# A change to a kernel

A Trainium2 kernel in Tile for eight cores. Each change is traced through the code before it is run; then its result is given, and at the end why.

## The reference

~~~python
import numpy as np
import jax
import jax.numpy as jnp
def _softmax(x, axis=-1):
    return jax.nn.softmax(x, axis=axis)
def _gelu(x):
    return jax.nn.gelu(x, approximate=True)
def _silu(x):
    return jax.nn.silu(x)
def _sigmoid(x):
    return jax.nn.sigmoid(x)
def _layernorm(x, axis=-1, eps=1e-05):
    m = jnp.mean(x, axis=axis, keepdims=True)
    v = jnp.var(x, axis=axis, keepdims=True)
    return (x - m) / jnp.sqrt(v + eps)
def _scatter_add(tgt, idx, src, axis=0):
    return tgt.at[idx].add(src)
def _segment_sum(src, seg, n):
    return jax.ops.segment_sum(src, seg, n)
kernel_name = 'mk_xattn_ffn_d1_seqx_r4_3297f5'
def setup_float32(seed: int=0):
    np.random.seed(seed)
    _w = jnp.asarray
    def _rec_inputs():
        import jax
        import jax.numpy as jnp
        _rk = jax.random.key(0)
        x = 7.22e-05 + 1 * jax.random.normal(jax.random.fold_in(_rk, 1), (32, 256, 256), jnp.float32)
        _lenS = 256 - jax.random.randint(jax.random.fold_in(_rk, 7), (32,), 0, max(1, 256 // 4) + 1, jnp.int32)
        _lenS2 = 77 - jax.random.randint(jax.random.fold_in(_rk, 8), (32,), 0, max(1, 77 // 4) + 1, jnp.int32)
        _ctx_1024P = jax.random.normal(jax.random.fold_in(_rk, 11), (32, 16, 256), jnp.float32)
        _ctx_1024c = jax.random.dirichlet(jax.random.fold_in(_rk, 511), 0.3 * jnp.ones((16,), jnp.float32), (32, 77))
        _ctx_1024t = jnp.einsum('bsk,bkd->bsd', _ctx_1024c, _ctx_1024P)
        _ctx_1024t = _ctx_1024t * jax.lax.rsqrt(jnp.mean(jnp.square(_ctx_1024t)) + 1e-12) * 0.953939
        ctx_1024 = 4.13588e-05 + 0.999923 * (_ctx_1024t + 0.3 * jax.random.normal(jax.random.fold_in(_rk, 611), (32, 77, 256), jnp.float32))
        return (x, ctx_1024)
    x, ctx_1024 = _rec_inputs()
    def _L0_xattn_setup():
        import jax, jax.numpy as jnp
        import numpy as np
        B, T, D, H = (4, 512, 256, 8)
        HD = D // H
        def _heads(t):
            b, t_, _ = t.shape
            return t.reshape(b, t_, H, HD).transpose(0, 2, 1, 3)
        key = jax.random.key(0)
        ks = jax.random.split(key, 10)
        s = 1.0 / np.sqrt(D)
        return {'x': jax.random.normal(ks[0], (B, T, D), jnp.float32), 'y': jax.random.normal(ks[1], (B, T, D), jnp.float32), 'Wq': jax.random.normal(ks[2], (D, D), jnp.float32) * s, 'bq': jnp.zeros((D,), jnp.float32), 'Wk': jax.random.normal(ks[3], (D, D), jnp.float32) * s, 'bk': jnp.zeros((D,), jnp.float32), 'Wv': jax.random.normal(ks[4], (D, D), jnp.float32) * s, 'bv': jnp.zeros((D,), jnp.float32), 'Wo': jax.random.normal(ks[5], (D, D), jnp.float32) * s, 'bo': jnp.zeros((D,), jnp.float32)}
    _L0_xattn_all = _L0_xattn_setup()
    _L0_xattn_in = {k: v for k, v in _L0_xattn_all.items() if k in ('Wq', 'bq', 'Wk', 'bk', 'Wv', 'bv', 'Wo', 'bo')}
    del _L0_xattn_all
    def _L0_ffn_setup():
        import jax, jax.numpy as jnp
        import numpy as np
        D_IN, D_HID = (256, 1024)
        def _ternary(key, shape):
            return jax.random.randint(key, shape, -1, 2).astype(jnp.float32)
        def _tlin(x, w, s):
            return jnp.einsum('bsi,oi->bso', x, w) * s
        key = jax.random.key(0)
        ks = jax.random.split(key, 12)
        inv = lambda fan: 1.0 / np.sqrt(fan).astype(np.float32)
        return {'x': jax.random.normal(ks[0], (4, 512, D_IN), dtype=jnp.float32), 'w1_w': _ternary(ks[1], (D_HID, D_IN)), 'w1_s': jax.random.uniform(ks[2], (D_HID,), dtype=jnp.float32) * inv(D_IN), 'w2_w': _ternary(ks[3], (D_HID, D_IN)), 'w2_s': jax.random.uniform(ks[4], (D_HID,), dtype=jnp.float32) * inv(D_IN), 'h1_w': _ternary(ks[5], (D_HID, D_HID)), 'h1_s': jax.random.uniform(ks[6], (D_HID,), dtype=jnp.float32) * inv(D_HID), 'h2_w': _ternary(ks[7], (D_HID, D_HID)), 'h2_s': jax.random.uniform(ks[8], (D_HID,), dtype=jnp.float32) * inv(D_HID), 'w3_w': _ternary(ks[9], (D_IN, D_HID)), 'w3_s': jax.random.uniform(ks[10], (D_IN,), dtype=jnp.float32) * inv(D_HID)}
    _L0_ffn_all = _L0_ffn_setup()
    _L0_ffn_in = {k: v for k, v in _L0_ffn_all.items() if k in ('w1_w', 'w1_s', 'w2_w', 'w2_s', 'h1_w', 'h1_s', 'h2_w', 'h2_s', 'w3_w', 'w3_s')}
    del _L0_ffn_all
    return {'x': x, 'ctx_1024': ctx_1024, 'L0_xattn_Wq': _L0_xattn_in['Wq'], 'L0_xattn_bq': _L0_xattn_in['bq'], 'L0_xattn_Wk': _L0_xattn_in['Wk'], 'L0_xattn_bk': _L0_xattn_in['bk'], 'L0_xattn_Wv': _L0_xattn_in['Wv'], 'L0_xattn_bv': _L0_xattn_in['bv'], 'L0_xattn_Wo': _L0_xattn_in['Wo'], 'L0_xattn_bo': _L0_xattn_in['bo'], 'L0_ffn_w1_w': _L0_ffn_in['w1_w'], 'L0_ffn_w1_s': _L0_ffn_in['w1_s'], 'L0_ffn_w2_w': _L0_ffn_in['w2_w'], 'L0_ffn_w2_s': _L0_ffn_in['w2_s'], 'L0_ffn_h1_w': _L0_ffn_in['h1_w'], 'L0_ffn_h1_s': _L0_ffn_in['h1_s'], 'L0_ffn_h2_w': _L0_ffn_in['h2_w'], 'L0_ffn_h2_s': _L0_ffn_in['h2_s'], 'L0_ffn_w3_w': _L0_ffn_in['w3_w'], 'L0_ffn_w3_s': _L0_ffn_in['w3_s']}
def reference_float32(x, ctx_1024, L0_xattn_Wq, L0_xattn_bq, L0_xattn_Wk, L0_xattn_bk, L0_xattn_Wv, L0_xattn_bv, L0_xattn_Wo, L0_xattn_bo, L0_ffn_w1_w, L0_ffn_w1_s, L0_ffn_w2_w, L0_ffn_w2_s, L0_ffn_h1_w, L0_ffn_h1_s, L0_ffn_h2_w, L0_ffn_h2_s, L0_ffn_w3_w, L0_ffn_w3_s):
    import jax
    import jax.numpy as jnp
    def _L0_xattn_ref(x, y, Wq, bq, Wk, bk, Wv, bv, Wo, bo):
        import jax, jax.numpy as jnp
        import numpy as np
        B, T, D, H = (4, 512, 256, 8)
        HD = D // H
        def _heads(t):
            b, t_, _ = t.shape
            return t.reshape(b, t_, H, HD).transpose(0, 2, 1, 3)
        Tq, Tk = (x.shape[1], y.shape[1])
        q = _heads(x @ Wq.T + bq)
        k = _heads(y @ Wk.T + bk)
        v = _heads(y @ Wv.T + bv)
        scale = 1.0 / np.sqrt(HD)
        logits = jnp.einsum('bhqd,bhkd->bhqk', q, k) * scale
        causal = jnp.triu(jnp.full((Tq, Tk), -jnp.inf, jnp.float32), k=1)
        logits = logits + causal
        attn = jax.nn.softmax(logits, axis=-1)
        ctx = jnp.einsum('bhqk,bhkd->bhqd', attn, v)
        ctx = ctx.transpose(0, 2, 1, 3).reshape(x.shape[0], Tq, D)
        out = ctx @ Wo.T + bo
        return out
    def _L0_ffn_ref(x, w1_w, w1_s, w2_w, w2_s, h1_w, h1_s, h2_w, h2_s, w3_w, w3_s):
        import jax, jax.numpy as jnp
        import numpy as np
        D_IN, D_HID = (256, 1024)
        def _ternary(key, shape):
            return jax.random.randint(key, shape, -1, 2).astype(jnp.float32)
        def _tlin(x, w, s):
            return jnp.einsum('bsi,oi->bso', x, w) * s
        h = jax.nn.silu(_tlin(x, w1_w, w1_s)) * _tlin(x, w2_w, w2_s)
        h = jax.nn.gelu(_tlin(h, h1_w, h1_s), approximate=False)
        h = jax.nn.gelu(_tlin(h, h2_w, h2_s), approximate=False)
        return _tlin(h, w3_w, w3_s)
    x = x + _L0_xattn_ref(_layernorm(x, axis=-1), ctx_1024, L0_xattn_Wq, L0_xattn_bq, L0_xattn_Wk, L0_xattn_bk, L0_xattn_Wv, L0_xattn_bv, L0_xattn_Wo, L0_xattn_bo)
    x = x + _L0_ffn_ref(_layernorm(x, axis=-1), L0_ffn_w1_w, L0_ffn_w1_s, L0_ffn_w2_w, L0_ffn_w2_s, L0_ffn_h1_w, L0_ffn_h1_s, L0_ffn_h2_w, L0_ffn_h2_s, L0_ffn_w3_w, L0_ffn_w3_s)
    return x
_drawn_inputs = setup_float32
def setup_float32(seed=0):
    import zlib
    import numpy as np
    out = dict(_drawn_inputs(seed))
    spreads = {'L0_xattn_bq': (0.0, 0.1),
     'L0_xattn_bk': (0.0, 0.1),
     'L0_xattn_bv': (0.0, 0.1),
     'L0_xattn_bo': (0.0, 0.1)}
    factors = {}
    for name, (base, spread) in spreads.items():
        noise = np.random.default_rng([zlib.crc32(name.encode()), seed]).standard_normal(out[name].shape)
        drawn = base * np.exp(spread * noise) if base else spread * noise
        out[name] = jnp.asarray(drawn.astype(out[name].dtype))
    for name, factor in factors.items():
        out[name] = (out[name] * factor).astype(out[name].dtype)
    return out
def setup_inputs():
    return {k: jnp.asarray(v).astype(jnp.bfloat16) for k, v in setup_float32(0).items()}
def reference(**inputs):
    out = reference_float32(**{k: v.astype(jnp.float32) for k, v in inputs.items()})
    return jax.tree.map(lambda v: v.astype(jnp.bfloat16), out)
~~~

## The kernel

This version passes the check below. Lines that stand in the diff are not repeated here, as marked.

~~~python
from concourse import mybir
import concourse.bass as bass
AF = mybir.ActivationFunctionType
# ... lines 4 to 15 stand in the diff
def input_shard_spec():
    return {
        "x": (ALL, None, None),
        "ctx_1024": (ALL, None, None),
        "L0_ffn_w1_w": (ALL, None),
        "L0_ffn_w1_s": (ALL,),
        "L0_ffn_w2_w": (ALL, None),
        "L0_ffn_w2_s": (ALL,),
        "L0_ffn_h1_w": (ALL, None),
        "L0_ffn_h1_s": (ALL,),
        "L0_ffn_h2_w": (ALL, None),
# ... lines 27 to 265 stand in the diff
                    nc.tensor.transpose(ps[:, k], ws[:, o + k * P:o + (k + 1) * P], ident[:])
                mt = cp.tile([P, nblk, P], BF, name=f"mine{pi}")
                (nc.vector.tensor_copy if pi % 2 else nc.scalar.copy)(out=mt[:], in_=ps[:])
                inc = coll.remote_dma_broadcast_einops(dst[:], mt[:], remote_sem=coll.sems[pi], repeat="R p k f -> S p R k f")
                mine.append((pi, inc, dst))
            ps = psf.tile([P, 256], BF, name="pw3", tag="f")
            for t in range(2):
                nc.tensor.transpose(ps[:, t * P:(t + 1) * P], w3s[:, t], ident[:])
            mt = cp.tile([P, 256], BF, name="mine3")
            nc.vector.tensor_copy(out=mt[:], in_=ps[:])
            inc = coll.remote_dma_broadcast_einops(w3a[:], mt[:], remote_sem=coll.sems[3], repeat="R p f -> S p R f")
# ... lines 277 to 287 stand in the diff
~~~

## The check

Each version is built for the chip and then run in the instruction-level simulator with its race detector on. The run must end, and the outputs must be finite and agree with the reference within bounds. A version can fail by a data race, a semaphore race, a deadlock, NaN or inf, wrong values, a read of memory that it has not written, or a refusal by the build. The simulator fills memory that was never written with NaN and refuses most reads of bytes that still belong to an earlier tile. Tile gives a tile its slot at its first write; tiles of one tag take their slots in the order in which the code first writes them, while other ready work may be reordered; a deadlock over slots is found when the kernel is built. The race detector takes semaphore waits and drains, with what follows from them, as order. Queue order serves between TensorE's matmuls and transposes, except in the row-tile case below; on another engine it does not order a compute instruction's write after an earlier compute instruction's read, whatever the distance. It also counts as data races, when nothing orders them, two engines on one PSUM bank and 32-partition quadrant, reads included; two matmuls from different row tiles of one tiling mode into one bank and quadrant; and two Pool instructions in which different Q7 cores both read or both write the same 16 partitions, the cores being counted from each operand's start partition. A wait on an engine's compute instruction covers its earlier compute instructions. Most reads of SBUF or PSUM bytes last written under another tensor's name are refused, padding included.

## Change 1, to the kernel above

~~~diff
--- before.py
+++ after.py
@@ -4,12 +4,16 @@
 ALU = mybir.AluOpType
 BF = mybir.dt.bfloat16
 F32 = mybir.dt.float32
+I32 = mybir.dt.int32
 AX = mybir.AxisListType
 ALL = ("core_a", "core_b", "hbm")
 P = 128
 NB = 4
 TK = 77
+KM = 64
+KR = TK - KM
 H = 8
+NR = H * KR
 NEG = -1.0e30
 EPS = 1e-5
 SCALE = 32.0 ** -0.5
@@ -27,239 +31,344 @@
         "L0_ffn_h2_s": (ALL,),
         "L0_ffn_w3_w": (None, ALL),
     }
+def _merge(main, side, ratio):
+    acc = 0.0
+    for _ in main:
+        acc += ratio
+        while acc >= 1.0 and side is not None:
+            acc -= 1.0
+            if next(side, "end") == "end":
+                side = None
+    if side is not None:
+        for _ in side:
+            pass
 def kernel(tc, ins, outs):
     nc = tc.nc
     out = outs[0]
     x_in = ins["x"]
     ctx_in = ins["ctx_1024"]
+    NT = 2 * NB
     with (
         tc.sbuf_pool(name="const", bufs=1) as cp,
         tc.sbuf_pool(name="work", bufs=2) as wp,
         tc.psum_pool(name="psf", bufs=4) as psf,
-        tc.psum_pool(name="pss", bufs=1) as pss,
+        tc.psum_pool(name="pss", bufs=2) as pss,
         tc.psum_pool(name="pst", bufs=2) as pst,
     ):
+        nc.scalar.preload_act_table_set("natural_log_exp_and_others")
         xs = cp.tile([P, NB, 2, 256], BF, name="xs")
         cx = cp.tile([TK, NB, 256], BF, name="cx")
-        wn = {}
-        nc.sync.dma_start(out=xs[:, 0], in_=x_in[0].rearrange("(t p) d -> p t d", p=P))
-        nc.scalar.dma_start(out=cx[:], in_=ctx_in.rearrange("b k d -> k b d"))
-        for i, n in enumerate(("Wq", "Wk", "Wv", "Wo")):
-            wn[n] = cp.tile([P, 2, 256], BF, name="n_" + n)
-            (nc.sync if i % 2 == 0 else nc.scalar).dma_start(
-                out=wn[n][:], in_=ins["L0_xattn_" + n].rearrange("(t p) d -> p t d", p=P))
-        bq = cp.tile([P, 2], BF, name="bq")
-        bk = cp.tile([P, 2], BF, name="bk")
-        nc.sync.dma_start(out=bq[:], in_=ins["L0_xattn_bq"].rearrange("(t p) -> p t", p=P))
-        nc.scalar.dma_start(out=bk[:], in_=ins["L0_xattn_bk"].rearrange("(t p) -> p t", p=P))
-        bv = cp.tile([TK, 256], BF, name="bv")
+        wn = {n: cp.tile([P, 2, 256], BF, name="n_" + n) for n in ("Wq", "Wk", "Wv", "Wo")}
+        bias = cp.tile([P, 3, 2], BF, name="bias")
         bo = cp.tile([P, 256], BF, name="bo")
-        nc.gpsimd.dma_start(out=bv[:], in_=ins["L0_xattn_bv"][:].partition_broadcast(TK))
-        nc.gpsimd.dma_start(out=bo[:], in_=ins["L0_xattn_bo"][:].partition_broadcast(P))
+        sc = cp.tile([P, 6], BF, name="sc")
         wnat = cp.tile([P, 2560], BF, name="wnat")
         w3nat = cp.tile([P, 2, P], BF, name="w3nat")
-        sc = cp.tile([P, 6], BF, name="sc")
         offs = {"w1": (0, 256), "w2": (256, 256), "h1": (512, 1024), "h2": (1536, 1024)}
+        def ldx(e, b):
+            e.dma_start(out=xs[:, b], in_=x_in[b].rearrange("(t p) d -> p t d", p=P))
+        def ldw(e, n):
+            e.dma_start(out=wn[n][:], in_=ins["L0_xattn_" + n].rearrange("(t p) d -> p t d", p=P))
+        def ldf(e, n):
+            o, w = offs[n]
+            e.dma_start(out=wnat[:, o:o + w], in_=ins[f"L0_ffn_{n}_w"][:])
+        ldx(nc.sync, 0)
+        ldw(nc.scalar, "Wk")
+        nc.sync.dma_start(out=cx[:], in_=ctx_in.rearrange("b k d -> k b d"))
+        ldw(nc.scalar, "Wq")
+        for i, n in enumerate(("bk", "bq", "bv")):
+            nc.gpsimd.dma_start(out=bias[:, i], in_=ins["L0_xattn_" + n].rearrange("(t p) -> p t", p=P))
+        ldw(nc.sync, "Wv")
+        ldw(nc.scalar, "Wo")
+        ldf(nc.sync, "w1")
+        ldf(nc.scalar, "w2")
         for i, n in enumerate(("w1", "w2", "h1", "h2")):
-            o, w = offs[n]
-            e = nc.sync if i % 2 == 0 else nc.scalar
-            e.dma_start(out=wnat[:, o:o + w], in_=ins[f"L0_ffn_{n}_w"][:])
-            e.dma_start(out=sc[:, i:i + 1], in_=ins[f"L0_ffn_{n}_s"].rearrange("(p o) -> p o", o=1))
+            (nc.sync if i % 2 == 0 else nc.scalar).dma_start(
+                out=sc[:, i:i + 1], in_=ins[f"L0_ffn_{n}_s"].rearrange("(p o) -> p o", o=1))
+        nc.sync.dma_start(out=bo[:], in_=ins["L0_xattn_bo"][:].partition_broadcast(P))
+        ldf(nc.sync, "h1")
+        ldf(nc.scalar, "h2")
         nc.sync.dma_start(out=w3nat[:], in_=ins["L0_ffn_w3_w"].rearrange("(t p) i -> p t i", p=P))
         nc.scalar.dma_start(out=sc[:, 4:6], in_=ins["L0_ffn_w3_s"].rearrange("(t p) -> p t", p=P))
         for b in range(1, NB):
-            nc.sync.dma_start(out=xs[:, b], in_=x_in[b].rearrange("(t p) d -> p t d", p=P))
-        ident = cp.tile([P, P], BF, name="ident")
-        nc.gpsimd.memset(ident[:], 1.0)
-        nc.gpsimd.affine_select(out=ident[:], in_=ident[:], pattern=[[-1, P]], compare_op=ALU.is_equal,
-                                fill=0.0, base=0, channel_multiplier=1)
-        mask = cp.tile([P, TK], F32, name="mask")
-        nc.gpsimd.memset(mask[:], 0.0)
-        nc.gpsimd.affine_select(out=mask[:], in_=mask[:], pattern=[[-1, TK]], compare_op=ALU.is_ge,
-                                fill=NEG, base=0, channel_multiplier=1)
-        kblk = cp.tile([P, 2, NB, 4, TK], BF, name="kblk")
-        nc.gpsimd.memset(kblk[:], 0.0)
-        vext = cp.tile([TK, NB, H, 33], BF, name="vext")
-        nc.gpsimd.memset(vext[:, :, :, 32:33], 1.0)
-        scf = cp.tile([P, 6], F32, name="scf")
-        bqf = cp.tile([P, 2], F32, name="bqf")
-        bkf = cp.tile([P, 2], F32, name="bkf")
-        nc.vector.tensor_copy(out=bqf[:], in_=bq[:])
-        nc.vector.tensor_copy(out=bkf[:], in_=bk[:])
-        nc.vector.tensor_copy(out=scf[:], in_=sc[:])
+            ldx(nc.sync, b)
         w12a = cp.tile([P, 8, 4, P], BF, name="w12a")
         h1a = cp.tile([P, 8, 8, P], BF, name="h1a")
         h2a = cp.tile([P, 8, 8, P], BF, name="h2a")
         w3a = cp.tile([P, 8, 256], BF, name="w3a")
-        oall = cp.tile([P, 8, NB, 2, 256], BF, name="oall")
-        I32 = mybir.dt.int32
-        def layernorm(dst, src, n=2):
-            st = wp.tile([P, n, 6], F32, name="st", bufs=4)
-            mv = wp.tile([P, n, 2], F32, name="mv", bufs=4)
-            for t in range(n):
-                nc.vector.bn_stats(out=st[:, t], in_=src[:, t])
+        oall = cp.tile([P, NT, 8, 256], BF, name="oall")
+        groups = [list(range(8))]
+        TG = [(0,), (1,), (2, 3), (4, 5), (6,), (7,)]
+        coll_cm = tc.collective(replica_groups=groups, shared_outs=[w12a[:], h1a[:], h2a[:], w3a[:], oall[:]],
+                                sems=4 + len(TG))
+        coll = coll_cm.__enter__()
+        ident = cp.tile([P, P], BF, name="ident")
+        nc.vector.memset(ident[:], 1.0)
+        nc.gpsimd.affine_select(out=ident[:], in_=ident[:], pattern=[[-1, P]], compare_op=ALU.is_equal,
+                                fill=0.0, base=0, channel_multiplier=1)
+        kblk = cp.tile([P, 2, NB, 4, TK], BF, name="kblk")
+        nc.vector.memset(kblk[:], 0.0)
+        mask = cp.tile([P, TK], F32, name="mask")
+        nc.vector.memset(mask[:], 0.0)
+        nc.gpsimd.affine_select(out=mask[:], in_=mask[:], pattern=[[-1, TK]], compare_op=ALU.is_ge,
+                                fill=NEG, base=0, channel_multiplier=1)
+        vm = cp.tile([P, NB, 4, 2, 33], BF, name="vm")
+        nc.gpsimd.memset(vm[:], 0.0)
+        nc.gpsimd.memset(vm[0:KM, :, :, 0, 32:33], 1.0)
+        nc.gpsimd.memset(vm[KM:P, :, :, 1, 32:33], 1.0)
+        bm = cp.tile([NR, H, 33], BF, name="bm")
+        nc.gpsimd.memset(bm[:], 1.0)
+        nc.gpsimd.affine_select(out=bm[:], in_=bm[:], pattern=[[-KR, H], [0, 33]], compare_op=ALU.is_ge,
+                                fill=0.0, base=0, channel_multiplier=1)
+        nc.gpsimd.affine_select(out=bm[:], in_=bm[:], pattern=[[KR, H], [0, 33]], compare_op=ALU.is_ge,
+                                fill=0.0, base=KR - 1, channel_multiplier=-1)
+        vr = cp.tile([NR, NB, H, 33], BF, name="vr")
+        for b in range(NB):
+            nc.gpsimd.tensor_copy(out=vr[:, b], in_=bm[:])
+        epst = cp.tile([P, 1], F32, name="epst")
+        nc.vector.memset(epst[:], EPS)
+        biasf = cp.tile([P, 3, 2], F32, name="biasf")
+        nc.vector.tensor_copy(out=biasf[:], in_=bias[:])
+        def ln_stats(srcs, act):
+            n = len(srcs)
+            st = wp.tile([P, 2, 6], F32, name="st", bufs=4)
+            mv = wp.tile([P, 2, 2], F32, name="mv", bufs=4)
+            for t, s_ in enumerate(srcs):
+                nc.vector.bn_stats(out=st[:, t], in_=s_)
                 nc.vector.bn_aggr(out=mv[:, t], in_=st[:, t])
-            v = wp.tile([P, n], F32, name="v", bufs=4)
-            s = wp.tile([P, n], I32, name="s", bufs=4)
-            y = wp.tile([P, n], I32, name="y", bufs=4)
-            a = wp.tile([P, n], F32, name="a", bufs=4)
-            yf = y[:].bitcast(F32)
-            nc.vector.tensor_scalar(out=v[:], in0=mv[:, :, 1], scalar1=EPS, scalar2=None, op0=ALU.add)
-            nc.vector.tensor_scalar(out=s[:], in0=v[:].bitcast(I32), scalar1=1, scalar2=None,
-                                    op0=ALU.logical_shift_right)
-            nc.vector.tensor_scalar(out=y[:], in0=s[:], scalar1=-1.0, scalar2=1597463007.0,
-                                    op0=ALU.mult, op1=ALU.add)
-            for _ in range(3):
-                nc.vector.scalar_tensor_tensor(out=a[:], in0=yf, scalar=-0.5, in1=yf, op0=ALU.mult, op1=ALU.mult)
-                nc.vector.tensor_tensor(out=a[:], in0=a[:], in1=v[:], op=ALU.mult)
-                nc.vector.scalar_tensor_tensor(out=yf, in0=a[:], scalar=1.5, in1=yf, op0=ALU.add, op1=ALU.mult)
-            for t in range(n):
-                nc.vector.tensor_scalar(out=dst[:, t], in0=src[:, t], scalar1=mv[:, t, 0:1], scalar2=yf[:, t:t + 1],
-                                        op0=ALU.subtract, op1=ALU.mult)
-        def transpose_in(dst, src):
-            ps = pst.tile([P, 2, 256], BF, name="pT", tag="t")
-            for t in range(2):
-                for k in range(2):
-                    nc.tensor.transpose(ps[:, k, t * P:(t + 1) * P], src[:, t, k * P:(k + 1) * P], ident[:])
-            nc.vector.tensor_copy(out=dst, in_=ps[:])
-        wT = {}
-        for n in ("Wq", "Wk", "Wv", "Wo"):
-            wT[n] = cp.tile([P, 2, 256], BF, name="t_" + n)
-            ps = pst.tile([P, 2, 256], BF, name="pT", tag="t")
+            y = wp.tile([P, 2], I32, name="y", bufs=4)
+            yf = y[:, 0:n].bitcast(F32)
+            a = wp.tile([P, 2], F32, name="a", bufs=4)[:, 0:n]
+            if act:
+                nc.scalar.activation(out=a, in_=mv[:, 0:n, 1], func=AF.Ln, bias=epst[:])
+                nc.scalar.activation(out=yf, in_=a, func=AF.Exp, scale=-0.5)
+            else:
+                v = wp.tile([P, 2], F32, name="v", bufs=4)[:, 0:n]
+                s = wp.tile([P, 2], I32, name="s", bufs=4)[:, 0:n]
+                nc.vector.tensor_scalar(out=v, in0=mv[:, 0:n, 1], scalar1=EPS, scalar2=None, op0=ALU.add)
+                nc.vector.tensor_scalar(out=s, in0=v.bitcast(I32), scalar1=1, scalar2=None,
+                                        op0=ALU.logical_shift_right)
+                nc.vector.tensor_scalar(out=y[:, 0:n], in0=s, scalar1=-1.0, scalar2=1597463007.0,
+                                        op0=ALU.mult, op1=ALU.add)
+                for _ in range(3):
+                    nc.vector.scalar_tensor_tensor(out=a, in0=yf, scalar=-0.5, in1=yf, op0=ALU.mult, op1=ALU.mult)
+                    nc.vector.tensor_tensor(out=a, in0=a, in1=v, op=ALU.mult)
+                    nc.vector.scalar_tensor_tensor(out=yf, in0=a, scalar=1.5, in1=yf, op0=ALU.add, op1=ALU.mult)
+            return mv, yf
+        def ln_apply(dst, src, mv, yf, t):
+            nc.vector.tensor_scalar(out=dst, in0=src, scalar1=mv[:, t, 0:1], scalar2=yf[:, t:t + 1],
+                                    op0=ALU.subtract, op1=ALU.mult)
+        def transp2(dst, src, eng):
+            ps = pst.tile([P, 2, P], BF, name="pT", tag="t")
+            for k in range(2):
+                nc.tensor.transpose(ps[:, k], src[:, k * P:(k + 1) * P], ident[:])
+            if eng is nc.scalar:
+                nc.scalar.copy(out=dst, in_=ps[:])
+            else:
+                nc.vector.tensor_copy(out=dst, in_=ps[:])
+        wT = {n: cp.tile([P, 2, 256], BF, name="t_" + n) for n in wn}
+        def wtrans(n):
+            ps = psf.tile([P, 2, 256], BF, name="pWT", tag="f")
             for t in range(2):
                 for k in range(2):
                     nc.tensor.transpose(ps[:, k, t * P:(t + 1) * P], wn[n][:, t, k * P:(k + 1) * P], ident[:])
             nc.scalar.copy(out=wT[n][:], in_=ps[:])
         cT = cp.tile([P, 2, NB, TK], BF, name="cT")
-        pc = pst.tile([P, 2, NB, 80], BF, name="pc", tag="t")
-        for b in range(NB):
+        cTm = cp.tile([P, 2, NB, 2, KM], BF, name="cTm")
+        cTr = cp.tile([P, 2, NB, H, KR], BF, name="cTr")
+        def ctx_T(bs):
+            n = len(bs)
+            pc = psf.tile([P, 2, NB, 80], BF, name="pc", tag="f")
+            for i, b in enumerate(bs):
+                for k in range(2):
+                    nc.tensor.transpose(pc[:, k, i, 0:TK], cx[:, b, k * P:(k + 1) * P], ident[0:TK, 0:TK])
+            nc.vector.tensor_copy(out=cT[:, :, bs[0]:bs[0] + n], in_=pc[:, :, 0:n, 0:TK])
+            e = nc.vector if bs[0] == 0 else nc.gpsimd
+            for b in bs:
+                e.tensor_copy(out=cTm[:, :, b], in_=cT[:, :, b, 0:KM].unsqueeze(2).to_broadcast([P, 2, 2, KM]))
+                e.tensor_copy(out=cTr[:, :, b], in_=cT[:, :, b, KM:TK].unsqueeze(2).to_broadcast([P, 2, H, KR]))
+        def kproj(bs):
+            b0, n = bs[0], len(bs)
+            for m in range(2):
+                pk = psf.tile([P, NB, TK], F32, name="pk", tag="f")
+                for k in range(2):
+                    nc.tensor.matmul(pk[:, 0:n], wT["Wk"][:, k, m * P:(m + 1) * P], cT[:, k, b0:b0 + n],
+                                     start=k == 0, stop=k == 1)
+                for j in range(4):
+                    r = slice(32 * j, 32 * j + 32)
+                    if j % 2:
+                        nc.scalar.activation(out=kblk[r, m, b0:b0 + n, j, :], in_=pk[r, 0:n], func=AF.Identity,
+                                             bias=biasf[r, 0, m:m + 1])
+                    else:
+                        nc.vector.tensor_scalar(out=kblk[r, m, b0:b0 + n, j, :], in0=pk[r, 0:n],
+                                                scalar1=biasf[r, 0, m:m + 1], scalar2=None, op0=ALU.add)
+        def vproj(b):
+            pv = psf.tile([P, 2, 256], F32, name="pv", tag="f")
             for k in range(2):
-                nc.tensor.transpose(pc[:, k, b, 0:TK], cx[:, b, k * P:(k + 1) * P], ident[0:TK, 0:TK])
-        nc.vector.tensor_copy(out=cT[:], in_=pc[:, :, :, 0:TK])
-        for m in range(2):
-            pk = pst.tile([P, NB, TK], F32, name="pk", tag="t")
+                nc.tensor.matmul(pv[:, 0], cTm[:, k, b].rearrange("p i k -> p (i k)"),
+                                 wT["Wv"][:, k], start=k == 0, stop=k == 1)
             for k in range(2):
-                nc.tensor.matmul(pk[:], wT["Wk"][:, k, m * P:(m + 1) * P], cT[:, k],
+                nc.tensor.matmul(pv[0:NR, 1], cTr[:, k, b].rearrange("p h k -> p (h k)"),
+                                 wT["Wv"][:, k], start=k == 0, stop=k == 1)
+            pm = pv[:, 0].rearrange("p (c i d) -> p c i d", i=2, d=32)
+            nc.vector.tensor_copy(out=vm[0:KM, b, :, 0, 0:32], in_=pm[0:KM, :, 0])
+            nc.vector.tensor_copy(out=vm[KM:P, b, :, 1, 0:32], in_=pm[KM:P, :, 1])
+            nc.vector.tensor_tensor(out=vr[:, b, :, 0:32], in0=pv[0:NR, 1].rearrange("p (h d) -> p h d", d=32),
+                                    in1=bm[:, :, 0:32], op=ALU.mult)
+        cvec = cp.tile([P, 256], F32, name="cvec")
+        def cvec_proj():
+            ps = psf.tile([P, 256], F32, name="pcv", tag="f")
+            for k in range(2):
+                nc.tensor.matmul(ps[:], bias[:, 2, k:k + 1].to_broadcast([P, P]), wT["Wo"][:, k],
                                  start=k == 0, stop=k == 1)
-            for j in range(4):
-                nc.vector.tensor_scalar(
-                    out=kblk[32 * j:32 * j + 32, m, :, j, :], in0=pk[32 * j:32 * j + 32],
-                    scalar1=bkf[32 * j:32 * j + 32, m:m + 1], scalar2=None, op0=ALU.add)
-        for b in range(NB):
-            pv = pst.tile([TK, 256], F32, name="pv", tag="t")
-            for k in range(2):
-                nc.tensor.matmul(pv[:], cT[:, k, b], wT["Wv"][:, k], start=k == 0, stop=k == 1)
-            nc.vector.tensor_tensor(
-                out=vext[:, b, :, 0:32], in0=pv[:].rearrange("p (h d) -> p h d", d=32),
-                in1=bv[:].rearrange("p (h d) -> p h d", d=32), op=ALU.add)
+            nc.vector.tensor_tensor(out=cvec[:], in0=ps[:], in1=bo[:], op=ALU.add)
         x1s = {}
         xT1s = {}
-        def attention(b):
-            xb = wp.tile([P, 2, 256], F32, name="xb")
-            for t in range(2):
-                nc.gpsimd.tensor_tensor(out=xb[:, t], in0=xs[:, b, t], in1=bo[:], op=ALU.add)
-            xh = wp.tile([P, 2, 256], BF, name="xh")
-            layernorm(xh, xs[:, b])
-            xT = wp.tile([P, 2, 256], BF, name="xT")
-            transpose_in(xT[:], xh)
-            qT = wp.tile([P, 2, 256], BF, name="qT")
-            for m in range(2):
-                pq = pst.tile([P, 256], F32, name="pq", tag="t")
-                for k in range(2):
-                    nc.tensor.matmul(pq[:], wT["Wq"][:, k, m * P:(m + 1) * P], xT[:, k], start=k == 0, stop=k == 1)
-                nc.vector.tensor_scalar(out=qT[:, m], in0=pq[:], scalar1=bqf[:, m:m + 1], scalar2=None, op0=ALU.add)
-            x1 = wp.tile([P, 2, 256], F32, name="x1", bufs=3)
-            x1s[b] = x1
-            xh1 = wp.tile([P, 2, 256], BF, name="xh1")
-            for t in range(2):
-                S = pss.tile([P, 2, 512], F32, name="S")
+        def attention(ts, act):
+            b = ts[0] // 2
+            n = len(ts)
+            srcs = [xs[:, b, t % 2] for t in ts]
+            mv, yf = ln_stats(srcs, act)
+            xh = wp.tile([P, 2, 256], BF, name="xh", bufs=3)
+            for i in range(n):
+                ln_apply(xh[:, i], srcs[i], mv, yf, i)
+            yield
+            xT = [None] * n
+            qT = [None] * n
+            for i in range(n):
+                xT[i] = wp.tile([P, 2, P], BF, name="xT", bufs=4)
+                transp2(xT[i][:], xh[:, i], nc.vector)
+                yield
+            for i in range(n):
+                pq = pst.tile([P, 2, P], F32, name="pq", tag="t")
                 for m in range(2):
-                    nc.tensor.matmul(S[:, m, 0:4 * TK], qT[:, m, t * P:(t + 1) * P],
-                                     kblk[:, m, b].rearrange("p j k -> p (j k)"), start=True, stop=True)
-                Sv = S[:, :, 0:4 * TK].rearrange("p m (j k) -> p m j k", k=TK)
-                if t == 0:
-                    mb = mask[:].unsqueeze(1).unsqueeze(1).to_broadcast([P, 2, 4, TK])
-                    nc.vector.tensor_tensor(out=Sv, in0=Sv, in1=mb, op=ALU.add)
-                mx = wp.tile([P, 2, 4, 1], F32, name="mx")
-                nc.vector.tensor_reduce(out=mx[:].rearrange("p m j o -> p m (j o)"), in_=Sv, axis=AX.X, op=ALU.max)
-                Sm = wp.tile([P, 2, 4, TK], BF, name="Sm")
-                nc.vector.tensor_tensor(out=Sm[:], in0=Sv, in1=mx[:].to_broadcast([P, 2, 4, TK]), op=ALU.subtract)
-                Pm = wp.tile([P, H, TK], BF, name="Pm")
-                nc.scalar.activation(out=Pm[:].rearrange("p h k -> p (h k)"),
-                                     in_=Sm[:].rearrange("p m j k -> p (m j k)"), func=AF.Exp, scale=SCALE)
-                pP = pst.tile([TK, H, P], BF, name="pP", tag="t")
-                for h in range(H):
-                    nc.tensor.transpose(pP[:, h], Pm[:, h], ident[:])
-                PT = wp.tile([TK, H, P], BF, name="PT")
-                nc.scalar.copy(out=PT[:], in_=pP[:])
+                    for k in range(2):
+                        nc.tensor.matmul(pq[:, m], wT["Wq"][:, k, m * P:(m + 1) * P], xT[i][:, k],
+                                         start=k == 0, stop=k == 1)
+                qT[i] = wp.tile([P, 2, P], BF, name="qT", bufs=4)
+                nc.vector.tensor_tensor(out=qT[i][:], in0=pq[:], in1=biasf[:, 1].unsqueeze(2).to_broadcast([P, 2, P]),
+                                        op=ALU.add)
+                yield
+            Pm = [wp.tile([P, H, KM], BF, name="Pm", bufs=4) for i in range(n)]
+            Pr = [wp.tile([P, H, KR], BF, name="Pr", bufs=4) for i in range(n)]
+            for i in range(n):
+                Sm = wp.tile([P, H, TK], BF, name="Sm", bufs=3)
+                for m in range(2):
+                    S = pss.tile([P, 4, TK], F32, name="S")
+                    nc.tensor.matmul(S[:], qT[i][:, m], kblk[:, m, b], start=True, stop=True)
+                    if ts[i] % 2 == 0:
+                        nc.vector.tensor_tensor(out=S[:], in0=S[:], in1=mask[:].unsqueeze(1).to_broadcast([P, 4, TK]),
+                                                op=ALU.add)
+                    mx = wp.tile([P, 4, 1], F32, name="mx", bufs=4)
+                    nc.vector.tensor_reduce(out=mx[:, :, 0], in_=S[:], axis=AX.X, op=ALU.max)
+                    hs = slice(4 * m, 4 * m + 4)
+                    nc.vector.tensor_tensor(out=Sm[:, hs], in0=S[:], in1=mx[:].to_broadcast([P, 4, TK]), op=ALU.subtract)
+                    nc.scalar.activation(out=Pm[i][:, hs], in_=Sm[:, hs, 0:KM], func=AF.Exp, scale=SCALE)
+                    yield
+                nc.scalar.activation(out=Pr[i][:], in_=Sm[:, :, KM:TK], func=AF.Exp, scale=SCALE)
+            x1 = wp.tile([P, 2, 256], F32, name="x1", bufs=4)
+            for i in range(n):
+                xb = wp.tile([P, 256], F32, name="xb", bufs=4)
+                nc.gpsimd.tensor_tensor(out=xb[:], in0=srcs[i], in1=cvec[:], op=ALU.add)
+                pP = pst.tile([P, 5, P], BF, name="pP", tag="t")
+                for c in range(4):
+                    nc.tensor.transpose(pP[:, c], Pm[i][:, 2 * c:2 * c + 2].rearrange("p h k -> p (h k)"), ident[:])
+                nc.tensor.transpose(pP[0:NR, 4], Pr[i][:].rearrange("p h k -> p (h k)"), ident[:])
+                PT = wp.tile([P, 5, P], BF, name="PT", bufs=3)
+                nc.scalar.copy(out=PT[:, 0:4], in_=pP[:, 0:4])
+                nc.vector.tensor_copy(out=PT[0:NR, 4], in_=pP[0:NR, 4])
+                yield
                 pO = pst.tile([P, H, 33], F32, name="pO", tag="t")
-                for h in range(H):
-                    nc.tensor.matmul(pO[:, h], PT[:, h], vext[:, b, h], start=True, stop=True)
-                rz = wp.tile([P, H, 1], F32, name="rz")
+                for c in range(4):
+                    nc.tensor.matmul(pO[:, 2 * c:2 * c + 2], PT[:, c], vm[:, b, c], start=True, stop=False,
+                                     skip_group_check=True)
+                nc.tensor.matmul(pO[:], PT[0:NR, 4], vr[:, b], start=False, stop=True, skip_group_check=True)
+                rz = wp.tile([P, H, 1], F32, name="rz", bufs=3)
                 nc.vector.reciprocal(out=rz[:], in_=pO[:, :, 32:33])
-                O = wp.tile([P, H, 32], BF, name="O")
+                O = wp.tile([P, H, 32], BF, name="O", bufs=3)
                 nc.vector.tensor_tensor(out=O[:], in0=pO[:, :, 0:32], in1=rz[:].to_broadcast([P, H, 32]), op=ALU.mult)
-                pOT = pst.tile([P, 2, P], BF, name="pOT", tag="t")
-                Of = O[:].rearrange("p h d -> p (h d)")
-                for k in range(2):
-                    nc.tensor.transpose(pOT[:, k], Of[:, k * P:(k + 1) * P], ident[:])
-                OT = wp.tile([P, 2, P], BF, name="OT")
-                nc.scalar.copy(out=OT[:], in_=pOT[:])
+                yield
+                OT = wp.tile([P, 2, P], BF, name="OT", bufs=3)
+                transp2(OT[:], O[:].rearrange("p h d -> p (h d)"), nc.scalar)
+                yield
                 py = pst.tile([P, 256], F32, name="py", tag="t")
                 for k in range(2):
                     nc.tensor.matmul(py[:], OT[:, k], wT["Wo"][:, k], start=k == 0, stop=k == 1)
-                nc.vector.tensor_tensor(out=x1[:, t], in0=py[:], in1=xb[:, t], op=ALU.add)
-            layernorm(xh1, x1)
-            xT1 = wp.tile([P, 2, 256], BF, name="xT1")
-            xT1s[b] = xT1
-            transpose_in(xT1[:], xh1)
-        def ffn(b, coll, recv):
-            xT1 = xT1s[b]
-            x1 = x1s[b]
-            hT = wp.tile([P, 8, 256], BF, name="hT")
-            for mp in range(4):
-                p1 = psf.tile([P, 2, 256], F32, name="p1", tag="f")
-                p2 = psf.tile([P, 2, 256], F32, name="p2", tag="f")
+                nc.vector.tensor_tensor(out=x1[:, i], in0=py[:], in1=xb[:], op=ALU.add)
+                yield
+            mv, yf = ln_stats([x1[:, i] for i in range(n)], act)
+            xh1 = wp.tile([P, 2, 256], BF, name="xh1", bufs=3)
+            xT1 = wp.tile([P, 2, n * P], BF, name=f"xT1_{n}", bufs=3)
+            for i in range(n):
+                ln_apply(xh1[:, i], x1[:, i], mv, yf, i)
+                transp2(xT1[:, :, i * P:(i + 1) * P], xh1[:, i], nc.vector)
+                yield
+            x1s[ts] = x1
+            xT1s[ts] = xT1
+        sem_i = [4]
+        def ffn(ts):
+            n = len(ts)
+            N = n * P
+            G = 4 // n
+            xT1 = xT1s[ts]
+            x1 = x1s[ts]
+            hT = wp.tile([P, 8, N], BF, name="hT", tag="hg", bufs=5)
+            for mp in range(8 // G):
+                p1 = psf.tile([P, G, N], F32, name="p1", tag="f")
+                p2 = psf.tile([P, G, N], F32, name="p2", tag="f")
                 for pp, w0 in ((p1, 0), (p2, 2)):
-                    for i in range(2):
+                    for i in range(G):
                         for k in range(2):
-                            nc.tensor.matmul(pp[:, i], w12a[:, 2 * mp + i, w0 + k], xT1[:, k], start=k == 0, stop=k == 1)
-                sl = wp.tile([P, 2, 256], BF, name="sl")
-                nc.scalar.activation(out=sl[:], in_=p1[:], func=AF.Silu)
-                nc.vector.tensor_tensor(out=hT[:, 2 * mp:2 * mp + 2], in0=sl[:], in1=p2[:], op=ALU.mult)
+                            nc.tensor.matmul(pp[:, i], w12a[:, G * mp + i, w0 + k], xT1[:, k], start=k == 0, stop=k == 1)
+                ms = slice(G * mp, G * mp + G)
+                th = wp.tile([P, G, N], BF, name="th", tag="th", bufs=3)
+                nc.scalar.activation(out=th[:], in_=p1[:], func=AF.Tanh, scale=0.5)
+                u = wp.tile([P, G, N], F32, name="u", tag="u", bufs=3)
+                nc.vector.scalar_tensor_tensor(out=u[:], in0=th[:], scalar=1.0, in1=p1[:], op0=ALU.add, op1=ALU.mult)
+                nc.vector.tensor_tensor(out=hT[:, ms], in0=u[:], in1=p2[:], op=ALU.mult)
+                yield
             cur = hT
             for nm, wa in (("g1", h1a), ("g2", h2a)):
-                g = wp.tile([P, 8, 256], BF, name=nm)
-                for mp in range(4):
-                    p1 = psf.tile([P, 2, 256], F32, name="p1", tag="f")
-                    for i in range(2):
+                g = wp.tile([P, 8, N], BF, name="g", tag="hg", bufs=5)
+                for mp in range(8 // G):
+                    p1 = psf.tile([P, G, N], F32, name="p1", tag="f")
+                    for i in range(G):
                         for k in range(8):
-                            nc.tensor.matmul(p1[:, i], wa[:, 2 * mp + i, k], cur[:, k], start=k == 0, stop=k == 7)
-                    nc.scalar.activation(out=g[:, 2 * mp:2 * mp + 2], in_=p1[:], func=AF.Gelu)
+                            nc.tensor.matmul(p1[:, i], wa[:, G * mp + i, k], cur[:, k], start=k == 0, stop=k == 7)
+                        if i % G == G // 2 - 1:
+                            yield
+                    nc.scalar.activation(out=g[:, G * mp:G * mp + G], in_=p1[:], func=AF.Gelu)
+                    yield
                 cur = g
-            ob = wp.tile([P, 2, 256], BF, name="ob")
+            ob = wp.tile([P, n, 256], BF, name=f"ob{n}")
             p3 = psf.tile([P, 2, 256], F32, name="p3", tag="f")
-            for t in range(2):
+            for t in range(n):
                 for k in range(8):
                     nc.tensor.matmul(p3[:, t], cur[:, k, t * P:(t + 1) * P], w3a[:, k], start=k == 0, stop=k == 7)
-            nc.vector.tensor_tensor(out=ob[:], in0=p3[:], in1=x1[:], op=ALU.add)
-            inc = coll.remote_dma_broadcast_einops(oall[:, :, b], ob[:], remote_sem=recv, repeat="R p t f -> S p R t f")
-            coll.wait_inc(recv, inc, acquire=[oall[:, :, b]])
-            ov = out.rearrange("(r b) (t p) d -> b t p r d", b=NB, p=P)
-            for t in range(2):
-                (nc.sync if t == 0 else nc.scalar).dma_start(out=ov[b, t], in_=oall[:, :, b, t])
-        groups = [list(range(8))]
-        with tc.collective(replica_groups=groups, shared_outs=[w12a[:], h1a[:], h2a[:], w3a[:], oall[:]], sems=8) as coll:
-            ws = cp.tile([P, 2560], BF, name="ws")
+                yield
+            nc.vector.tensor_tensor(out=ob[:], in0=p3[:, 0:n], in1=x1[:, 0:n], op=ALU.add)
+            recv = coll.sems[sem_i[0]]
+            sem_i[0] += 1
+            dst = oall[:, ts[0]:ts[0] + n]
+            inc = coll.remote_dma_broadcast_einops(dst, ob[:], remote_sem=recv, repeat="R p t f -> S p t R f")
+            coll.wait_inc(recv, inc, acquire=[dst])
+            ov = out.rearrange("(r q) t d -> r q t d", r=8).rearrange("r q (t p) d -> (q t) p r d", p=P)
+            for t in ts:
+                (nc.sync if t % 2 == 0 else nc.scalar).dma_start(out=ov[t], in_=oall[:, t])
+        scf = cp.tile([P, 6], F32, name="scf")
+        ws = cp.tile([P, 2560], BF, name="ws")
+        w3s = cp.tile([P, 2, P], BF, name="w3s")
+        mine = []
+        def wprep():
+            nc.gpsimd.tensor_copy(out=scf[:], in_=sc[:])
+            nc.gpsimd.tensor_scalar(out=scf[:, 1:2], in0=scf[:, 1:2], scalar1=0.5, scalar2=None, op0=ALU.mult)
             for i, n in enumerate(("w1", "w2", "h1", "h2")):
                 o, w = offs[n]
-                nc.vector.tensor_scalar(out=ws[:, o:o + w], in0=wnat[:, o:o + w], scalar1=scf[:, i:i + 1],
+                nc.gpsimd.tensor_scalar(out=ws[:, o:o + w], in0=wnat[:, o:o + w], scalar1=scf[:, i:i + 1],
                                         scalar2=None, op0=ALU.mult)
-            w3s = cp.tile([P, 2, P], BF, name="w3s")
             for t in range(2):
-                nc.vector.tensor_scalar(out=w3s[:, t], in0=w3nat[:, t], scalar1=scf[:, 4 + t:5 + t],
+                nc.gpsimd.tensor_scalar(out=w3s[:, t], in0=w3nat[:, t], scalar1=scf[:, 4 + t:5 + t],
                                         scalar2=None, op0=ALU.mult)
-            mine = []
             for pi, (o, nblk, dst) in enumerate(((0, 4, w12a), (512, 8, h1a), (1536, 8, h2a))):
                 ps = psf.tile([P, nblk, P], BF, name=f"pw{pi}", tag="f")
                 for k in range(nblk):
@@ -277,11 +386,39 @@
             mine.append((3, inc, w3a))
             for pi, inc, dst in mine:
                 coll.wait_inc(coll.sems[pi], inc, acquire=[dst[:]])
-            attention(0)
-            attention(1)
-            ffn(0, coll, coll.sems[4])
-            attention(2)
-            ffn(1, coll, coll.sems[5])
-            attention(3)
-            ffn(2, coll, coll.sems[6])
-            ffn(3, coll, coll.sems[7])
+        def run(g):
+            for _ in g:
+                pass
+        def chain(*gs):
+            for g in gs:
+                yield from g
+        def kv(bs):
+            ctx_T(bs)
+            yield
+            kproj(bs)
+            yield
+            for b in bs:
+                vproj(b)
+                yield
+        a0 = attention((1,), True)
+        next(a0)
+        wtrans("Wk")
+        ctx_T([0])
+        wtrans("Wq")
+        kproj([0])
+        next(a0)
+        wtrans("Wv")
+        wtrans("Wo")
+        cvec_proj()
+        vproj(0)
+        a1 = attention((0,), True)
+        run(a0)
+        run(a1)
+        wprep()
+        _merge(chain(ffn((1,)), ffn((0,))), chain(kv([1, 2, 3]), attention((2, 3), False)), 1.1)
+        _merge(ffn((2, 3)), attention((4, 5), False), 0.9)
+        _merge(ffn((4, 5)), attention((6, 7), False), 0.9)
+        _merge(chain(ffn((6, 7)) if False else iter(())), iter(()), 1)
+        TG7 = (6, 7)
+        run(ffn(TG7))
+        coll_cm.__exit__(None, None, None)
~~~

### Trace

1. The hunks in order.
 - Constants: `KM = 64`, `KR = 13`, `NR = 104`, `I32`, and the helper `_merge`.
 - Pools: `pss` goes to 2 bufs; psf 4 and pst 2 stay.
 - Loads are reordered; `bias` [P,3,2] replaces bq and bk, and `bv` goes.
 - The collective is entered early with `4 + len(TG)` semaphores.
 - New setup tiles: `vm`, `bm`, `vr`, `cTm`, `cTr`, `cvec`.
 - `ln_stats` gains an Ln/Exp path.
 - Attention becomes a generator over 128-row tiles. Its keys are split 64 + 13, and P·V accumulates in `pO`.
 - The ffn uses Tanh for Silu, tag "hg" with 5 bufs, and output groups by tile.
 - `wprep` does its scaling on Pool.
 - The tail holds the interleaving.

2. PSUM space. The largest psf tile is [P,2,256] F32 or [P,8,P] BF, 2048 B, one bank. `S` is 4·77·4 = 1232 B. In pst, `pP` is 5·128·2 = 1280 B and `pO` is 8·33·4 = 1056 B. That gives 4 + 2 + 2 = 8 banks, exactly all of them.

3. Does each bias reach its use? `("bk", "bq", "bv")` fills indices 0, 1, 2. kproj reads `biasf[r, 0, ...]`, q adds `biasf[:, 1]`, and `cvec_proj` multiplies `bias[:, 2, k:k+1]` by Wo. Since the attention weights sum to 1, bv·Woᵀ + bo is a constant row, and `xb` adds it. This is algebraically right.

4. Silu: `th = tanh(p1/2)`, then `(th + 1)·p1·p2`. It needs a factor 0.5, and `scf[:, 1:2]` is multiplied by 0.5 for w2. This agrees.

5. Head layout. Transposing `Pm[i][:, 2c:2c+2]` puts head 2c on partitions 0–63 and head 2c+1 on 64–127. `vm[0:KM, b, :, 0]` and `vm[KM:P, b, :, 1]` hold matching V blocks, with zeros elsewhere from `nc.gpsimd.memset(vm[:], 0.0)` and ones in column 32. For the rest, partition 13h + j belongs to head h. The two selects keep `p - 13h >= 0` and `13h + 12 - p >= 0`, so `bm` is block diagonal. `vr` is filled from `bm`, and its first 32 columns are then overwritten. Every byte read is written first, and starts 0 and 64 are quadrant starts.

6. Pool neighbours. `vm[KM:P]` counts Q7 cores from partition 64, while the memset of `vm[:]` served those partitions with cores 4–7. The bytes overlap, so this is a tracked write-after-write, which needs a semaphore wait. Tile derives a semaphore wait from such an overlap. The Trainium skill does not say how Tile treats this Pool pair, so a small doubt stays.

7. `pv` in vproj. The group on `pv[:, 0]` runs k = 0, 1 and ends before `pv[0:NR, 1]` starts. The second start clears bits in the bank, but the first group adds nothing more, so its data stays. This place is sound.

8. `pO`, the one place where groups stay open across other starts:
 `nc.tensor.matmul(pO[:, 2 * c:2 * c + 2], PT[:, c], vm[:, b, c], start=True, stop=False, ...)`, then `nc.tensor.matmul(pO[:], PT[0:NR, 4], vr[:, b], start=False, stop=True, ...)`.
 What do the written bits hold at the last matmul? The Trainium skill's "PSUM — Partial Sum Buffer" page states that a first matmul clears the bits of the whole 2 KiB bank on the quadrants it writes, not just those of its own columns. All five matmuls write 128 partitions of one bank.
 - c = 0: clear all, set columns 0–65.
 - c = 1: clear all, including 0–65; set 66–131.
 - c = 2: clear all, set 132–197.
 - c = 3: clear all, set 198–263.
 - Last: no start, 264 columns. Columns 0–197 have clear bits and are overwritten; only 198–263 are added to.
 So heads 0–5 lose keys 0–63, numerator and denominator alike, and only heads 6 and 7 are right. `skip_group_check=True` quiets a group check but changes no bit. TensorE order makes this the same on every schedule.

9. Is the result finite? The first tile is (1,), queries 128–255, with no mask. Heads 0–5 there get a softmax over keys 64–76 only: `pO[:, h, 32]` is the sum of 13 exponentials. It is normally positive, so the values are wrong but finite.
 The next tile is (0,), where the mask is added. For query row 0, keys 64–76 carry -1e30, while `mx` comes from key 0. `Sm` is about -1e30 in bf16 (in range) and Exp with scale 0.177 gives exactly 0. So all of `Pr` is 0 for rows 0–63. The last matmul writes 0 over column 32 of heads 0–5. `nc.vector.reciprocal(out=rz[:], in_=pO[:, :, 32:33])` gives inf, and `O` = 0 · inf = NaN. The OT transpose, Wo, x1 and layer norm carry it on.

10. Could something stop the run earlier? Semaphores: 10 declared, with indices 0–3 for weights and 4–8 for the five ffn calls (1,), (0,), (2,3), (4,5), (6,7). Each is used once. Enough.

11. Slots. In the merge, psf's p1 and p2 alternate with pc, pk and pv. Each tile's readers are traced in the same step or before the generator's next tile of that tag. hg needs the current and the next tile, and has 5. `Pm` and `Pr` have 4 slots for n = 2. `x1` lives until its ffn ends; with 4 slots at most two or three are alive. No cycle appears.

12. Generator order. `next(a0)` twice stops after xT, before any use of `wT["Wq"]`. kproj([0]) and vproj(0) precede `run(a0)`. Batch 1 comes from `kv([1, 2, 3])`, chained before attention((2,3)). `x1s[ts]` is set before each lazily started ffn reads it.

13. Bank sharing. `PT[:, 0:4]` is copied by ScalarE and `PT[0:NR, 4]` by VectorE, both reading `pP`'s bank. Tile serialises same-bank pairs of two engines within a tensor, so no collision follows. The same holds for the odd and even j of kproj.

14. The output view "(q t) p r d" merges strides 65536 and 32768, index 2q + t, matching `oall[:, t]`. All eight tiles are stored.

15. Weighing. The certain fault is step 8: four starts in one bank, then a non-start matmul across it. It would give wrong values everywhere in heads 0–5. On rows 0–63 of every even tile it would give a zero denominator, hence inf and NaN, which is met before any comparison of outputs. The Pool pair of step 6 is only a possible race and ranks lower. The forecast is a failure by inf or NaN.

Verdict before the run: it produces NaN or inf (chance of passing: 8 in 100).

### Result

The version produced NaN or inf.

~~~text
concourse.bass_interp.WorkerFailure: Worker process crashed during simulation: 1 (exit code 1), 3 (exit code 1), 4 (exit code 1), 5 (exit code 1), 6 (exit code 1), 7 (exit code 1), 8 (exit code 1)
Worker 1 raised bass_rust.NonfiniteError: rz_388 has 12288 nonfinite elements, 37.5%
(The other workers' errors are in this exception's `raised`, and on stderr.)
~~~

## Trying a fix

Steps 8 and 9 found it. `rz_388` is a core's `rz` tile. The 64 query rows and 6 heads of step 9 make 384 of 1024 values, exactly 37.5%, and 12288 is 32 times 384. One full-width start, placed first, orders all five matmuls by overlap.

~~~diff
--- before.py
+++ after.py
@@ -280,8 +280,8 @@
                 yield
                 pO = pst.tile([P, H, 33], F32, name="pO", tag="t")
+                nc.tensor.matmul(pO[:], PT[0:NR, 4], vr[:, b], start=True, stop=False, skip_group_check=True)
                 for c in range(4):
-                    nc.tensor.matmul(pO[:, 2 * c:2 * c + 2], PT[:, c], vm[:, b, c], start=True, stop=False,
+                    nc.tensor.matmul(pO[:, 2 * c:2 * c + 2], PT[:, c], vm[:, b, c], start=False, stop=True,
                                      skip_group_check=True)
-                nc.tensor.matmul(pO[:], PT[0:NR, 4], vr[:, b], start=False, stop=True, skip_group_check=True)
                 rz = wp.tile([P, H, 1], F32, name="rz", bufs=3)
                 nc.vector.reciprocal(out=rz[:], in_=pO[:, :, 32:33])
~~~

The full-width matmul now clears the bank once and sets the bits of all 264 columns; the four narrower ones add to their own 66. Row 0 then keeps the exponential of its largest key, so no denominator is zero. Tiles and PSUM space are unchanged. What remains is a fault hidden so far: a race between Pool memsets of `vm`, which start at partitions 0 and 64, or a deviation from the bf16 Tanh form. Chance of passing: 79 in 100.

The patched version passed the check.

The pass confirms that one start in `pO`'s bank, placed before the accumulations, closes the fault; the patched version was not run on a chip. It cures the arithmetic, and the 64 + 13 split stays. The four narrow ones share no columns, so what the arithmetic needs is only that each comes after the full-width one. They now also wait for the copy into `PT[0:NR, 4]`. No other printed place needs mending.

## Why change 1 failed

The rule, from the Trainium skill's "PSUM — Partial Sum Buffer": a matmul with the start flag clears the written bits of the whole 2 KiB bank on every quadrant it writes, and one without it adds only where a bit is set.

The old kernel used `start=True, stop=True` per head on `pO[:, h]`, so nothing accumulated across starts.

On a chip the same bits are cleared, by the measured rule of that page, so heads 0–5 would be wrong there too, with zero denominators on rows 0–63 of the even tiles.

The trace in hindsight. The forecast was right. Step 8 decided it by following the written bits through all five matmuls, and step 9 turned the loss into a zero denominator. Another order of the four narrow matmuls would leave a different pair of heads whole, but six heads would still be lost, since the full-width matmul overlaps all four and stays last. Step 6 left the two Pool writes of `vm` on a general statement about Tile; the patched version keeps those lines and passes the check, which settles that doubt for the checker only. Steps 11 and 13 leaned on Tile's allocation and its same-bank ordering without a full count; the pass bears them out for this build.

To carry over. When a change splits one product into several matmuls over parts of one PSUM bank, list the written bits per quadrant and column after each start flag, and check that no later start in the same quadrants falls between a write to some columns and an accumulation onto them. Where a group check is skipped, do this by hand.
